# A change to a kernel

A Trainium2 kernel in raw Bass. Each change is traced through the code before it is run; then its result is given, and at the end why.

## The inputs

The reference program's inputs, by name, type and shape:

~~~text
L0_attn_a_x: float32 [8, 512, 128]
L0_attn_a_Wq: float32 [128, 128]
L0_attn_a_bq: float32 [128]
L0_attn_a_Wk: float32 [128, 128]
L0_attn_a_bk: float32 [128]
L0_attn_a_Wv: float32 [128, 128]
L0_attn_a_bv: float32 [128]
L0_attn_a_Wo: float32 [128, 128]
L0_attn_a_bo: float32 [128]
L0_attn_a_rel_emb: float32 [32, 16]
L0_attn_b_Wq: float32 [128, 128]
L0_attn_b_bq: float32 [128]
L0_attn_b_Wk: float32 [128, 128]
L0_attn_b_bk: float32 [128]
L0_attn_b_Wv: float32 [128, 128]
L0_attn_b_bv: float32 [128]
L0_attn_b_Wp: float32 [128, 128]
L0_attn_b_bp: float32 [128]
L0_ffn_gate_w: float32 [128, 8]
L0_ffn_gate_b: float32 [8]
L0_ffn_w1: float32 [8, 128, 512]
L0_ffn_b1: float32 [8, 512]
L0_ffn_w2: float32 [8, 512, 128]
L0_ffn_b2: float32 [8, 128]
L0_ffn_ws1: float32 [128, 512]
L0_ffn_bs1: float32 [512]
L0_ffn_ws2: float32 [512, 128]
L0_ffn_bs2: float32 [128]
~~~

## The kernel

This version passes the check below. Parts that the changes do not touch are left out, as marked.

~~~python
from contextlib import ExitStack
import concourse.bass as bass
from concourse import mybir
F32 = mybir.dt.float32
F32R = mybir.dt.float32r
BF16 = mybir.dt.bfloat16
F16 = mybir.dt.float16
ALU = mybir.AluOpType
ACT = mybir.ActivationFunctionType
AX = mybir.AxisListType
P = 128
NB, SEQ, D = 8, 512, 128
KB = SEQ // P
NBLK = NB * KB
H, HD = 16, 8
HH = H // 2
NGRP = H // 4
E, NE, HID = 8, 9, 512
HC = HID // P
# ... lines 20 to 23 left out
SCALE = float(HD) ** -0.5
PQ = [0, 0, 0, 1, 1, 2]
PK = [0, 1, 2, 0, 1, 0]
# ... lines 27 to 35 stand in the diff
ROWBANKS = [[(3, 0, 512)], [(2, 0, 384), (0, 384, 128)], [(1, 0, 256)]]
COLBANKS = [[(0, 0, 512)], [(1, 0, 384), (3, 384, 128)], [(2, 0, 256)]]
# ... lines 38 to 51 stand in the diff
    block = ctx.enter_context(nc.Block())
    rows = x.rearrange("b (k p) d -> p (b k) d", p=P)
    @block.sync
    def _(sp):
# ... lines 56 to 58 left out
    def _(pool):
# ... lines 60 to 66 left out
class RelativeTables:
    COPIES = 16
    def __init__(self, nc, c, given, psum, room):
        self.nc = nc
        self.rel_emb, self.onehot, self.scratch = given
        self.keyhigh = c.sb("keyhigh", [P, H, NEAR], BF16)
        self.keylow = c.sb("keylow", [P, H, NEAR], F16)
        self.rowbias = c.sb("rowbias", [P, H, SEQ], BF16)
        self.rel, self.far = room[0][0:BUCKETS, 0:H], room[1][0:H, 2 * NV:2 * NV + 1]
        self.hot = room[0][0:BUCKETS, H:H + 2 * NV].rearrange("b (t n) -> b t n", t=2)
        self.vec = room[1][0:H, 0:2 * NV].rearrange("h (t n) -> h t n", t=2)
        self.parts = room[2][0:H, 0:3 * NV // 2].bitcast(BF16).rearrange("h (t n) -> h t n", t=3)
        self.up, self.down = psum
        names = "rel_loaded vec_full vec_chain vec_ready stored row_spread key_spread far_zeroed"
        self.s = {n: c.sem(n) for n in names.split()}
# ... lines 82 to 84 left out
    def store(self, sp):
        sp.wait_ge(self.s["vec_ready"], 1)
        dst = self.scratch.rearrange("t h c n -> h t c n")
        for t in range(3):
            sp.dma_start(dst[:, t], self.parts[:, t, :].unsqueeze(1).broadcast_to([H, self.COPIES, NV])).then_inc(
                self.s["stored"], 16)
        sp.wait_ge(self.s["stored"], 48)
# ... lines 92 to 97 left out
    def spread_rows(self, sp):
        self.spread(sp, 2, self.rowbias, 2 * P, 2 * P, "row_spread")
# ... lines 100 to 106 left out
        for t, bank in enumerate((self.up, self.down)):
            self.nc.tensor.matmul(bank[0:H, 0:NV], self.rel, self.hot[:, t, :], start=True,
                                  stop=True).then_inc(self.s["vec_full"], 1)
    def make_vectors(self, dve):
        nc, vec, parts, done = self.nc, self.vec, self.parts, [0]
        def link(ins):
            done[0] += 1
            ins.then_inc(self.s["vec_chain"], 1)
            dve.wait_ge(self.s["vec_chain"], done[0])
        dve.wait_ge(self.s["vec_full"], 2)
        link(nc.vector.tensor_copy(self.far, self.up[0:H, NV - 1:NV]))
        for t, bank in enumerate((self.up, self.down)):
# ... lines 119 to 121 left out
        link(nc.vector.memset(vec[:, 1, 2 * P:], MASK))
        nc.vector.tensor_copy(parts[:, 2, :], vec[:, 1, :])
        link(nc.vector.tensor_copy(parts[:, 0, :], vec[:, 0, :]))
# ... lines 125 to 130 stand in the diff
    def keys_ready(self, pe):
        pe.wait_ge(self.s["key_spread"], 32 * P // self.COPIES)
# ... lines 133 to 137 left out
class CausalTables:
    def __init__(self, nc, c):
        self.nc = nc
        self.keymask = c.sb("keymask", [P, P], BF16)
        self.rowmask = c.sb("rowmask", [P, SEQ], BF16)
# ... lines 143 to 149 stand in the diff
        nc.gpsimd.memset(self.rowmask[:], 0.0).then_inc(self.zeroed, 1)
        pool.wait_ge(self.zeroed, 2)
        nc.gpsimd.affine_select(out=self.keymask[:], in_=self.keymask[:], compare_op=ALU.is_ge, fill=MASK, base=0,
# ... lines 153 to 162 left out
def attention(nc, name, resid, ident, identb, half_power, passed, w, relative, scratch, maxima, zeros, loaded):
    with ExitStack() as ctx:
        c = Core(nc, ctx, name)
        scale = 1.0 if relative else SCALE
        qs = [c.sb(f"qs{i}", [P, H, SEQ], BF16) for i in range(2)]
        ks = [c.sb(f"ks{i}", [P, H, SEQ], BF16) for i in range(2)]
        wt = {n: c.sb(n, [P, D]) for n in ("wq", "wk", "wv", "wo")}
# ... lines 170 to 173 left out
        meanvar = c.sb("meanvar", [P, KB, 2])
        var_eps = c.sb("var_eps", [P, KB])
# ... lines 176 to 181 stand in the diff
        vaug = [c.sb(f"vaug{i}", [P, KB, H, 32]) for i in range(2)]
        rowmax = c.sb("rowmax", [P, H, KB])
        mrest = c.sb("mrest", [P, 2, KB, HH])
# ... lines 185 to 191 left out
        row_ps = [c.bank(f"row{i}") for i in range(3)]
        col_ps = [c.bank(f"col{i}") for i in range(3)]
        out_ps = c.bank("out")
# ... lines 195 to 211 stand in the diff
        for b in range(-2, NB + 1):
# ... lines 213 to 227 left out
        def earlier(like, base, what, arg):
            before = uses[like - 1]
            at = [n for n, u in enumerate(before) if u[1:3] == (what, arg)][0]
            return base - len(before) + at
        def number_of(like, base, what, arg):
            return base + [n for n, u in enumerate(uses[like]) if u[1:3] == (what, arg)][0]
# ... lines 234 to 236 left out
        def _(sp):
            tables.load(sp)
            for n in ("wq", "wk", "wv", "wo"):
                sp.dma_start(wt[n][:], w[n]).then_inc(s["w_loaded"], 16)
            sp.dma_start(bias_q[:], w["bq"].unsqueeze(1)).then_inc(s["w_loaded"], 16)
# ... lines 242 to 251 stand in the diff
                    for first, stride, count in runs:
                        of = scratch[par, which, first:first + (count if stride else 1), :, heads, :]
# ... lines 254 to 261 stand in the diff
                sp.wait_ge(s["m_stored"], stored)
                sp.dma_start(qs[par][MROW:MROW + 3, HH * half:HH * (half + 1), :],
                             maxima[half].rearrange("(a h) q -> a h q", a=3)).then_inc(s["m_loaded"], 16)
            def step(b, like, base):
# ... lines 266 to 273 stand in the diff
                        for which in range(2):
# ... lines 275 to 281 stand in the diff
                    if like == -2:
                        sp.dma_start(zeros, qs[0][0:3, 0:HH, :]).then_inc(s["zeros_stored"], 16)
# ... lines 284 to 296 stand in the diff
        def _(pool):
            def step(b, like, base):
                if 0 <= like + 2 < NB:
# ... lines 300 to 309 left out
                    for part in range(2):
                        pool.wait_ge(s["part_q"], m * 3 + part + 1)
                        src, dst = ((qk32, rest), (rest, qk32))[part]
# ... lines 313 to 321 left out
                    ins.then_inc(s["bias_added"], 1)
            run(pool, step)
        @block.tensor
        def _(pe):
# ... lines 326 to 332 stand in the diff
                    for blk, col, width in held:
                        ins = nc.tensor.matmul(row_ps[i][:, col:col + width], qs[par][:, h, P * blk:P * (blk + 1)],
                                               ks[par][:, h, 0:width], start=True, stop=True)
                    ins.then_inc(s["row_full"], 1)
# ... lines 337 to 363 left out
            def use(u, number, b, par):
                _, what, arg, which = u
                n = batch_of(b, which)
                npar = (par + {"old": 1, "cur": 0, "new": 1, "new2": 0}[which]) % 2
                if not (isinstance(number, int) and number == 0):
                    pe.wait_ge(s["work_read"], number)
                if what == "turn_x":
                    pe.wait_ge(s["xn_ready"], n + 1)
# ... lines 372 to 378 stand in the diff
                                               start=True, stop=True)
                elif what == "turn_max":
                    pe.wait_ge(s["m_split"], 2 * n + arg + 1)
# ... lines 382 to 393 left out
                elif what == "project":
                    for k in range(KB):
                        ins = nc.tensor.matmul(work[:, P * k:P * (k + 1)], ctxT[:, P * k:P * (k + 1)], wt["wo"][:],
                                               start=True, stop=True)
# ... lines 398 to 403 stand in the diff
                    if 0 <= like < NB:
# ... lines 405 to 409 left out
                    if h in (4, 8, 12) and 0 <= like < NB:
# ... lines 411 to 422 stand in the diff
                    if h % 4 == 0:
                        act.wait_ge(s["pv_done"], b * NGRP + h // 4 - 1)
                for i in range(3):
                    act.wait_ge(s["col_full"], b * (3 * H) + 3 * h + i + 1)
# ... lines 427 to 432 left out
            def read(u, number, b, par):
                _, what, arg, which = u
                n = batch_of(b, which)
                npar = (par + {"old": 1, "cur": 0, "new": 1, "new2": 0}[which]) % 2
                if what not in ("turn_x", "q", "k", "turn_max", "turn_out"):
# ... lines 438 to 443 stand in the diff
                elif what == "k":
                    ins = nc.scalar.activation(qk32[1][:], work[:], ACT.Identity, bias=bias_k[:])
                elif what == "turn_max":
                    if not (isinstance(n, int) and n == 0 and arg == 0):
                        act.wait_ge(s["m_stored"], n * 32 + 16 * arg)
                    ins = nc.scalar.copy(mT[:], work[0:3 * HH, :].bitcast(BF16)[:, 0:SEQ])
                else:
# ... lines 451 to 457 stand in the diff
                    m = b + 2
                    if part == 0:
                        act.wait_ge(s["work_read"], number_of(like, base, "qk"[which], 0) + 1)
# ... lines 461 to 481 left out
        def _(dve):
            def norm_stats(m):
                for k in range(KB):
                    ins = nc.vector.bn_stats(stats[:, k, :], resid[:, bass.ds(m * KB + k, 1), :].squeeze(1))
                ins.then_inc(s["ln_stats"], 1)
                dve.wait_ge(s["ln_stats"], m + 1)
                if not (isinstance(m, int) and m == 0):
                    dve.wait_ge(s["ln_rstd"], m)
                settle(dve, passed["dve"])
                for k in range(KB):
                    ins = nc.vector.bn_aggr(meanvar[:, k, :], stats[:, k, :])
                ins.then_inc(s["ln_mv"], 1)
# ... lines 494 to 515 left out
                nc.vector.tensor_scalar(mparts[:, :, 0, :], src, -1.0, None, ALU.mult).then_inc(s["m_chain"], 1)
# ... lines 517 to 520 left out
                nc.vector.tensor_copy(mparts[:, :, 1, :], mrest[:, 0]).then_inc(s["m_chain"], 1)
                dve.wait_ge(s["m_chain"], at + 3)
                nc.vector.tensor_tensor(mrest[:, 1], mrest[:, 0], mparts[:, :, 1, :], ALU.subtract).then_inc(s["m_chain"], 1)
                dve.wait_ge(s["m_chain"], at + 4)
                nc.vector.tensor_copy(mparts[:, :, 2, :], mrest[:, 1]).then_inc(s["m_split"], 1)
            def read(u, number, b, par):
                _, what, arg, which = u
                n = batch_of(b, which)
                npar = (par + {"old": 1, "cur": 0, "new": 1, "new2": 0}[which]) % 2
                if what == "turn_ctx":
                    dve.wait_ge(s["work_full"], number + 1)
                    turned = work[:].rearrange("p (x c) -> p x c", c=32)
                    count = n * NGRP + arg
                    nc.vector.reciprocal(rsum[:], turned[:, :, HD]).then_inc(s["r_ready"], 1)
                    dve.wait_ge(s["r_ready"], count + 1)
                    inv = rsum[:].rearrange("p (k t) -> p k t", t=4)
                    ins = nc.vector.tensor_tensor(ctxn[:, :, 4 * arg:4 * arg + 4, :],
# ... lines 538 to 543 stand in the diff
                    ins = nc.vector.tensor_tensor(vaug[npar][:, :, :, 0:HD],
                                                  work[:].rearrange("p (k h d) -> p k h d", h=H, d=HD), bias, ALU.add)
                    ins.then_inc(s["work_read"], 1)
# ... lines 547 to 552 left out
            def rest_of_k(m, part):
                if 0 <= part < 2:
                    dve.wait_ge(s["part_k"], m * 3 + part + 1)
                    src, dst = ((qk32, rest), (rest, qk32))[part]
                    nc.vector.tensor_tensor(dst[1][:], src[1][:], qkp[1][:, part], ALU.subtract).then_inc(s["rest_k"], 1)
            def prepare():
                tables.make_vectors(dve)
                for v in vaug:
                    nc.vector.memset(v[:, :, :, HD:32], 0.0).then_inc(s["v_set"], 1)
# ... lines 562 to 569 stand in the diff
                    if loaded:
# ... lines 571 to 599 stand in the diff
        pick = c.sb("pick", [P, E, P], BF16)
# ... lines 601 to 607 left out
        xnT = [c.sb(f"xnT{i}", [P, SEQ]) for i in range(2)]
        logit = c.sb("logit", [P, NBLK, E])
        tri = c.sb("tri", [P, E, E])
        want = c.sb("want", [P, E + 1])
        beats = c.sb("beats", [P, NBLK, E, E])
        less = c.sb("less", [P, KB, E, E])
        margin = c.sb("margin", [P, NBLK, E])
        top2 = c.sb("top2", [P, 2, NBLK, E])
        prod = c.sb("prod", [P, 2, NBLK, E])
        top = c.sb("top", [P, 2, NBLK])
        gap, ratio, wsum = (c.sb(n, [P, NBLK]) for n in ("gap", "ratio", "wsum"))
        share = c.sb("share", [P, 2, NBLK])
        comb, crest, crest2 = (c.sb(n, [P, NBLK, E]) for n in ("comb", "crest", "crest2"))
        cparts = c.sb("cparts", [P, NBLK, 3, E], BF16)
# ... lines 622 to 626 left out
        hh, hl = ([c.sb(f"{n}{i}", [P, HC, SEQ], F32R) for i in range(2)] for n in ("hh", "hl"))
# ... lines 628 to 630 left out
        out_ps = [c.bank(f"out{i}") for i in range(2)]
        weight_ps, turn_ps = c.bank("weight"), c.bank("turn")
# ... lines 633 to 639 stand in the diff
        LAST = NE - 1
        LAG = 3
        def run(eng, turn):
# ... lines 643 to 649 left out
            for b in range(NB):
# ... lines 651 to 656 stand in the diff
        def _(sp):
            def load(e, like):
# ... lines 659 to 681 left out
        def _(pool):
# ... lines 683 to 691 left out
            def rank(b):
                count = 4 * b
                def link(ins):
                    nonlocal count
                    count += 1
                    ins.then_inc(s["rank_chain"], 1)
                    pool.wait_ge(s["rank_chain"], count)
                pool.wait_ge(s["compared"], b + 1)
                ge = beats[:, blocks(b)]
                link(nc.gpsimd.tensor_tensor(ge, ge, tri[:].unsqueeze(1).broadcast_to([P, KB, E, E]), ALU.mult))
                link(nc.gpsimd.tensor_tensor(less[:], ge, ge.rearrange("p k e f -> p k f e"), ALU.subtract))
                for n in (4, 2):
                    link(nc.gpsimd.tensor_tensor(less[:, :, :, 0:n], less[:, :, :, 0:n], less[:, :, :, n:2 * n], ALU.add))
                nc.gpsimd.tensor_tensor(margin[:, blocks(b), :], less[:, :, :, 0], less[:, :, :, 1], ALU.add).then_inc(s["ranked"], 1)
                pool.wait_ge(s["ranked"], b + 1)
            def rank_constants():
                nc.gpsimd.memset(tri[:], 1.0).then_inc(s["zeroed"], 1)
                for n in range(E + 1):
                    nc.gpsimd.memset(want[:, n:n + 1], float(n + 1 - E))
                pool.wait_ge(s["zeroed"], 1)
                nc.gpsimd.affine_select(out=tri[:], in_=tri[:], compare_op=ALU.is_gt, fill=0.0, base=0,
                                        pattern=[[1, E], [-1, E]], channel_multiplier=0).then_inc(s["made"], 1)
                pool.wait_ge(s["made"], 1)
            def broadcast_constants():
                nc.gpsimd.memset(pick[:].bitcast(F32), 0.0).then_inc(s["zeroed"], 1)
                nc.gpsimd.memset(combT[:].bitcast(F32), 0.0).then_inc(s["zeroed"], 1)
                pool.wait_ge(s["zeroed"], 3)
                for part in range(3):
                    pool.wait_ge(s["made"], part + 1)
                    nc.gpsimd.affine_select(out=pick[:], in_=pick[:], compare_op=ALU.not_equal, fill=1.0, base=-E * part,
                                            pattern=[[-1, E], [0, P]], channel_multiplier=1).then_inc(s["made"], 1)
# ... lines 723 to 729 left out
                nc.gpsimd.tensor_copy(w2h[par][:], w2[par][:]).then_inc(s["w_high"], 1)
# ... lines 731 to 733 left out
                nc.gpsimd.tensor_tensor(w1l[par][:], w1[par][:], w1h[par][:].bitcast(F32), ALU.subtract).then_inc(s["w_split"], 1)
                nc.gpsimd.tensor_tensor(w2l[par][:], w2[par][:], w2h[par][:].bitcast(F32), ALU.subtract).then_inc(s["w_split"], 1)
            def turn(e, like, b):
# ... lines 737 to 741 left out
                if b == 1 and like + 1 < NE:
# ... lines 743 to 762 stand in the diff
            def turn_x(b):
# ... lines 764 to 769 left out
            def gate(b):
# ... lines 771 to 773 left out
                for k in range(KB):
# ... lines 775 to 791 stand in the diff
                    pe.wait_ge(s["w_split"], 2 * e + 1)
                if like == 0:
                    pe.wait_ge(s["xl_ready"], b + 1)
                for k in range(HC):
# ... lines 796 to 800 left out
                    nc.tensor.matmul(hid_ps[k][:], w1l[par][:, cols], xh[:, tokens(b)], start=False,
                                     stop=True).then_inc(s["hid_full"], 1)
# ... lines 803 to 808 stand in the diff
                                     start=True, stop=True).then_inc(s["weight_full"], 1)
                if b == 0:
                    pe.wait_ge(s["w_split"], 2 * e + 2)
# ... lines 812 to 820 left out
            def turn_back(b):
# ... lines 822 to 824 left out
                for k in range(KB):
                    n = b * KB + k
                    ins = nc.tensor.transpose(turn_ps[:, P * k:P * (k + 1)], acc[:, P * n:P * (n + 1)], ident[:])
# ... lines 828 to 835 stand in the diff
                    output(e - 1, like - 1, NB - 1)
                if like == 0 and b + 2 < NB:
# ... lines 838 to 843 stand in the diff
            pe.wait_ge(s["gate_loaded"], 64)
# ... lines 845 to 851 left out
        def _(act):
# ... lines 853 to 867 left out
            def rounded(like, b, t, k):
                if k == 0 and not (like == 0 and b < 2):
                    act.wait_ge(s["out_full"], t - 1)
                act.wait_ge(s["gelu_done"], t * HC + k + 1)
                nc.scalar.copy(hh[b % 2][:, k, :], hid[k][:]).then_inc(s["h_high"], 1)
# ... lines 873 to 878 stand in the diff
                    nc.scalar.activation(hid[k][:], hid_ps[k][:], ACT.Gelu,
                                         bias=b1[:, bass.ds(e, 1), k:k + 1].squeeze(1)).then_inc(s["gelu_done"], 1)
# ... lines 881 to 885 left out
                elif like > 0:
# ... lines 887 to 901 stand in the diff
            bring(0)
# ... lines 903 to 907 left out
        def _(dve):
            def norm_stats(b):
                for k in range(KB):
                    ins = nc.vector.bn_stats(stats[:, b % 2, k, :], resid[:, KB * b + k, :])
                ins.then_inc(s["ln_stats"], 1)
                dve.wait_ge(s["ln_stats"], b + 1)
                for k in range(KB):
                    ins = nc.vector.bn_aggr(meanvar[:, b % 2, k, :], stats[:, b % 2, k, :])
                ins.then_inc(s["ln_mv"], 1)
# ... lines 917 to 925 left out
            def logits(b):
# ... lines 927 to 931 left out
                nc.vector.tensor_tensor(beats[:, blocks(b)], mine.unsqueeze(2).broadcast_to([P, KB, E, E]),
                                        mine.unsqueeze(3).broadcast_to([P, KB, E, E]), ALU.is_ge).then_inc(s["compared"], 1)
            chained = [0]
            def link(ins):
# ... lines 936 to 962 stand in the diff
                dve.wait_ge(s["out_full"], t + 1)
                if like == 0:
                    nc.vector.tensor_scalar(acc[:, tokens(b)], out_ps[b % 2][:], bias, None, ALU.add).then_inc(s["combined"], 1)
# ... lines 966 to 968 left out
                    dve.wait_ge(s["added"], t - NB - 1)
# ... lines 970 to 982 stand in the diff
                                            ALU.subtract).then_inc(s["h_split"], 1)
# ... lines 984 to 987 left out
                if like == 0:
                    if b + 1 < NB:
                        logits(b + 1)
                    if b + 4 < NB:
# ... lines 992 to 999 stand in the diff
            norm_stats(1)
# ... lines 1001 to 1004 left out
                nc.vector.tensor_tensor(left[0][:], whole[0][:], part[0][:].bitcast(F32), ALU.subtract).then_inc(s["w_split"], 1)
# ... lines 1006 to 1014 left out
def hybrid(nc, x, a, m, f, rel_emb, onehot, out):
    nc.disable_value_cache = True
    with ExitStack() as ctx:
        resid = ctx.enter_context(nc.sbuf_tensor("resid", [P, NBLK, D], F32))
        ident = ctx.enter_context(nc.sbuf_tensor("ident", [P, P], F32))
        identb = ctx.enter_context(nc.sbuf_tensor("identb", [P, P], BF16))
        half_power = ctx.enter_context(nc.sbuf_tensor("half_power", [P, KB], F32))
        zeros = nc.dram_tensor("zeros", (3, HH, SEQ), BF16, kind="Internal").ap()
        scratch = nc.dram_tensor("qk_parts", (2, 2, 3, HD, H, SEQ), BF16, kind="Internal").ap()
# ... lines 1024 to 1042 left out
def kernel(**inputs):
# ... lines 1044 to 1048 left out
    def given(name, a):
        a = np.ascontiguousarray(a)
        arrays[f"in_{name}"] = a
        return nc.dram_tensor(f"in_{name}", a.shape, mybir.dt.from_np(a.dtype), kind="ExternalInput").ap()
# ... lines 1053 to 1075 left out
~~~

## The check

Each version is built for the chip and then run in the instruction-level simulator with its race detector on. The run must end, and the outputs must be finite and agree with the reference within bounds. A version can fail by a data race, a semaphore race, a deadlock, NaN or inf, wrong values, a read of memory that it has not written, or a refusal by the build. The simulator fills memory that was never written with NaN and refuses most reads of bytes that still belong to an earlier tile. The race detector takes semaphore waits and drains, with what follows from them, as order. Queue order serves between TensorE's matmuls and transposes, except in the row-tile case below; on another engine it does not order a compute instruction's write after an earlier compute instruction's read, whatever the distance. It also counts as data races, when nothing orders them, two engines on one PSUM bank and 32-partition quadrant, reads included; two matmuls from different row tiles of one tiling mode into one bank and quadrant; and two Pool instructions in which different Q7 cores both read or both write the same 16 partitions, the cores being counted from each operand's start partition. A wait on an engine's compute instruction covers its earlier compute instructions. Most reads of SBUF or PSUM bytes last written under another tensor's name are refused, padding included.

## Change 1, to the kernel above

~~~diff
--- before.py
+++ after.py
@@ -27,9 +27,11 @@
 NTERM = len(PQ)
 QRUNS = [(0, 0, 3), (1, 0, 2), (2, 0, 1)]
 KRUNS = [(0, 1, 3), (0, 1, 2), (0, 0, 1)]
+HALF_DMAS = len(QRUNS + KRUNS) + 1
 MROW = 96
 FAR = 113
 NEAR = P + FAR - 1
+TWO_ONES = float.fromhex("0x1.007f00p+0")
 NPB = 8
 PW = SEQ + (SEQ - P) + P + (SEQ - 2 * P)
 PCOL = {0: (0, 0), 1: (SEQ, P), 3: (2 * SEQ - P, 3 * P), 2: (2 * SEQ, 2 * P)}
@@ -38,14 +40,22 @@
 def settle(eng, passed):
     eng.sem_inc(passed, 1)
 class Core:
-    def __init__(self, nc, ctx, prefix):
-        self.nc, self.ctx, self.prefix = nc, ctx, prefix
+    def __init__(self, nc, ctx, prefix, clear=False):
+        self.nc, self.ctx, self.prefix, self.sems = nc, ctx, prefix, [] if clear else None
+        if clear:
+            ctx.callback(self.clear)
+    def clear(self):
+        self.nc.clear_and_free_semaphores(self.sems)
+        self.nc.all_engine_barrier()
     def sb(self, name, shape, dt=F32):
         return self.ctx.enter_context(self.nc.sbuf_tensor(f"{self.prefix}_{name}", shape, dt))
     def bank(self, name, dt=F32):
         return self.ctx.enter_context(self.nc.psum_tensor(f"{self.prefix}_{name}_ps", [P, 2048 // (4 if dt == F32 else 2)], dt))
     def sem(self, name):
-        return self.ctx.enter_context(self.nc.semaphore(f"{self.prefix}_{name}"))
+        if self.sems is None:
+            return self.ctx.enter_context(self.nc.semaphore(f"{self.prefix}_{name}"))
+        self.sems.append(self.nc.alloc_semaphore(f"{self.prefix}_{name}"))
+        return self.sems[-1]
 def load_constants(nc, ctx, x, resid, ident, identb, half_power, loaded):
     c = Core(nc, ctx, "init")
     zeroed, made = c.sem("zeroed"), c.sem("made")
@@ -125,6 +135,8 @@
         low = parts[:, 1, :].bitcast(F16)
         link(nc.vector.tensor_tensor(low, vec[:, 0, :], parts[:, 0, :], ALU.subtract))
         nc.vector.memset(low[:, 0:P - 1], 0.0).then_inc(self.s["vec_ready"], 1)
+    def banks_free(self, pe):
+        pe.wait_ge(self.s["vec_chain"], 2)
     def rows_ready(self, dve):
         dve.wait_ge(self.s["row_spread"], 16 * P // self.COPIES)
         dve.wait_ge(self.s["far_zeroed"], 1)
@@ -143,7 +155,7 @@
         self.zeroed, self.made = c.sem("mask_zeroed"), c.sem("mask_made")
     def load(self, sp):
         pass
-    store = spread_rows = spread_keys = look_up = make_vectors = load
+    store = spread_rows = spread_keys = look_up = make_vectors = banks_free = load
     def zero_far(self, pool):
         nc = self.nc
         nc.gpsimd.memset(self.keymask[:], 0.0).then_inc(self.zeroed, 1)
@@ -176,6 +188,8 @@
         rstd = c.sb("rstd", [P, KB])
         xn = c.sb("xn", [P, KB, D])
         xnT = [c.sb(f"xnT{i}", [P, SEQ]) for i in range(2)]
+        xh, xl = c.sb("xh", [P, SEQ], F32R), c.sb("xl", [P, SEQ], F32R)
+        wh, wl = ({n: c.sb(n + m, [P, D], F32R) for n in ("wq", "wk")} for m in "hl")
         qk32 = [c.sb(f"qk32_{i}", [P, SEQ]) for i in range(2)]
         rest = [c.sb(f"rest{i}", [P, SEQ]) for i in range(2)]
         qkp = [c.sb(f"qkp{i}", [P, 3, SEQ], BF16) for i in range(2)]
@@ -195,17 +209,17 @@
         work = c.bank("work")
         tables = RelativeTables(nc, c, relative, row_ps[0:2], prob) if relative else CausalTables(nc, c)
         names = ("w_loaded zeros_stored q_set k_set v_set bq_scaled ln_stats ln_mv ln_eps ln_rstd xn_ready part_q part_k rest_q rest_k "
-                 "scr_written half0_loaded half1_loaded row_full row_read m_chain m_split m_stored m_loaded col_full exp_done "
-                 " pv_done out_read work_full work_read r_ready bias_added").split()
+                 "scr_written half0_loaded0 half1_loaded0 half0_loaded1 half1_loaded1 row_full row_read m_chain m_split m_stored m_loaded col_full exp_done "
+                 " pv_done out_read work_full work_read r_ready bias_added w_high w_split xl_ready").split()
         s = {n: c.sem(n) for n in names}
         block = ctx.enter_context(nc.Block())
-        SLOTS = [(1, "turn_ctx", 3, "old"), (2, "turn_max", 1, "cur"), (3, "turn_out", 0, "old"), (4, "project", 0, "old"),
-                 (5, "turn_ctx", 0, "cur"), (6, "turn_x", 0, "new2"), (7, "q", 0, "new2"), (8, "k", 0, "new2"),
-                 (9, "turn_ctx", 1, "cur"), (10, "turn_max", 0, "new"), (11, "v", 0, "new"), (13, "turn_ctx", 2, "cur")]
+        SLOTS = [(1, "turn_ctx", 3, "old"), (2, "turn_out", 0, "old"), (3, "project", 0, "old"), (4, "turn_x", 0, "new2"),
+                 (5, "turn_max", 1, "cur"), (6, "q", 0, "new2"), (7, "k", 0, "new2"), (8, "turn_ctx", 0, "cur"),
+                 (9, "turn_ctx", 1, "cur"), (10, "v", 0, "new"), (11, "turn_max", 0, "new"), (13, "turn_ctx", 2, "cur")]
         def valid(b, which):
             n = {"old": b - 1, "cur": b, "new": b + 1, "new2": b + 2}[which]
             return 0 <= n < NB
-        EARLY = 6
+        EARLY = 4
         uses = {b: sorted((u[0] - EARLY * (b < 0 and u[3] == "new2"),) + u[1:] for u in SLOTS if valid(b, u[3]))
                 for b in range(-2, NB + 1)}
         first_use, total = {}, 0
@@ -242,10 +256,7 @@
             sp.dma_start(bias_k[:], w["bk"].unsqueeze(1)).then_inc(s["w_loaded"], 16)
             sp.dma_start(bias_v[:], w["bv"].partition_broadcast(P)).then_inc(s["w_loaded"], 16)
             sp.dma_start(bias_o[:], w["bo"].partition_broadcast(P)).then_inc(s["w_loaded"], 16)
-            tables.store(sp)
-            tables.spread_rows(sp)
             def load_half(m, par, half):
-                sp.dma_start(qs[par][MROW:MROW + 3, HH * half:HH * (half + 1), :], zeros).then_inc(s[f"half{half}_loaded"], 16)
                 heads = slice(HH * half, HH * (half + 1))
                 for which, (dst, runs) in enumerate(((qs[par], QRUNS), (ks[par], KRUNS))):
                     t = 0
@@ -254,8 +265,10 @@
                         if not stride:
                             of = of.broadcast_to([count, HD, HH, SEQ])
                         of = of.rearrange("t d h n -> t d (h n)")
-                        sp.dma_start(dst[HD * t:HD * (t + count), heads, :], of).then_inc(s[f"half{half}_loaded"], 16)
+                        sp.dma_start(dst[HD * t:HD * (t + count), heads, :], of).then_inc(s[f"half{half}_loaded{par}"], 16)
                         t += count
+            def clear_max(par, half):
+                sp.dma_start(qs[par][MROW:MROW + 3, HH * half:HH * (half + 1), :], zeros).then_inc(s[f"half{half}_loaded{par}"], 16)
             def load_max(number, par, half, stored):
                 sp.wait_ge(s["work_read"], number + 1)
                 sp.dma_start(maxima[half], mT[:]).then_inc(s["m_stored"], 16)
@@ -266,8 +279,6 @@
                 par = like % 2
                 if 0 <= like < NB:
                     load_max(number_of(like, base, "turn_max", 1), par, 1, b * 32 + 32)
-                if 0 <= like + 1 < NB:
-                    load_max(number_of(like, base, "turn_max", 0), 1 - par, 0, b * 32 + 48)
                 if 0 <= like + 2 < NB:
                     m = b + 2
                     for part in range(3):
@@ -275,7 +286,6 @@
                             sp.wait_ge(s[f"part_{'qk'[which]}"], m * 3 + part + 1)
                             sp.dma_start(scratch[par, which, part].rearrange("d h n -> h d n"),
                                          qkp[which][:, part]).then_inc(s["scr_written"], 16)
-                    sp.wait_ge(s["scr_written"], (m + 1) * 96)
                     if like < 0:
                         sp.wait_ge(s["q_set"], like + 3)
                         sp.wait_ge(s["k_set"], like + 3)
@@ -284,13 +294,23 @@
                         sp.wait_ge(s["zeros_stored"], 16)
                     if like >= 0:
                         sp.wait_ge(s["col_full"], b * (3 * H) + 3 * HH)
+                    clear_max(par, 0)
+                    sp.wait_ge(s["scr_written"], (m + 1) * 96)
                     load_half(m, par, 0)
+                    if like == -2:
+                        tables.store(sp)
+                        tables.spread_rows(sp)
+                if 0 <= like < NB - 1:
+                    load_max(number_of(like, base, "turn_max", 0), 1 - par, 0, b * 32 + 48)
                 if 0 <= like + 2 < NB:
                     if like >= 0:
                         sp.wait_ge(s["col_full"], b * (3 * H) + 3 * H)
-                    load_half(b + 2, par, 1)
+                    clear_max(par, 1)
+                    load_half(m, par, 1)
                 if like == -2:
                     tables.spread_keys(sp)
+                if like == -1:
+                    load_max(number_of(like, base, "turn_max", 0), 1 - par, 0, 16)
             run(sp, step)
             sp.wait_ge(s["w_loaded"], 128)
         @block.gpsimd
@@ -326,7 +346,7 @@
             pe.wait_ge(s["w_loaded"], 128)
             def rows(n, par, h):
                 if h % HH == 0:
-                    pe.wait_ge(s[f"half{h // HH}_loaded"], (n + 1) * ((len(QRUNS + KRUNS) + 1) * 16))
+                    pe.wait_ge(s[f"half{h // HH}_loaded{par}"], (n - par) * (HALF_DMAS * 8) + HALF_DMAS * 16)
                 for i, held in enumerate(ROWBANKS):
                     if not (isinstance(n, int) and n == 0 and h == 0):
                         pe.wait_ge(s["row_read"], n * (3 * H) + 3 * (h - 1) + i + 1)
@@ -372,7 +392,12 @@
                     for k in range(KB):
                         ins = nc.tensor.transpose(work[:, P * k:P * (k + 1)], xn[:, k, :], ident[:])
                 elif what in "qk":
-                    ins = nc.tensor.matmul(work[:], wt["w" + what][:], xnT[npar][:], start=True, stop=True)
+                    if what == "q":
+                        if isinstance(n, int) and n == 0:
+                            pe.wait_ge(s["w_split"], 2)
+                        pe.wait_ge(s["xl_ready"], n + 1)
+                    for m, (left, right) in enumerate(((wh, xh), (wh, xl), (wl, xh))):
+                        ins = nc.tensor.matmul(work[:], left["w" + what][:], right[:], start=(m == 0), stop=(m == 2))
                 elif what == "v":
                     for k in range(KB):
                         ins = nc.tensor.matmul(work[:, P * k:P * (k + 1)], xnT[npar][:, P * k:P * (k + 1)], wt["wv"][:],
@@ -398,6 +423,8 @@
                 ins.then_inc(s["work_full"], 1)
             def step(b, like, base):
                 par = like % 2
+                if like == -1:
+                    tables.banks_free(pe)
                 if like == 0:
                     tables.keys_ready(pe)
                 for h in range(H):
@@ -411,12 +438,14 @@
                         values(b, par, h // 4 - 1)
                     for u, number in work_uses(like, base, h):
                         use(u, number, b, par)
-                    if like == -2 and h == 0:
+                    if like == -2 and h == 2:
                         tables.look_up(pe)
             run(pe, step)
         @block.scalar
         def _(act):
             act.wait_ge(s["w_loaded"], 128)
+            for n in ("wq", "wk"):
+                nc.scalar.copy(wh[n][:], wt[n][:]).then_inc(s["w_high"], 1)
             act.wait_ge(s["bq_scaled"], 1)
             def probabilities(b, h):
                 if h >= NPB or not (isinstance(b, int) and b == 0):
@@ -438,6 +467,7 @@
                     return
                 act.wait_ge(s["work_full"], number + 1)
                 if what == "turn_x":
+                    nc.scalar.copy(xh[:], work[:])
                     ins = nc.scalar.copy(xnT[npar][:], work[:])
                 elif what == "q":
                     ins = nc.scalar.activation(qk32[0][:], work[:], ACT.Identity, bias=bias_qs[:], scale=scale)
@@ -451,7 +481,7 @@
                     ins = nc.scalar.copy(ctxT[:], work[:])
                 ins.then_inc(s["work_read"], 1)
             def round_part(b, like, base, h):
-                for which, first in ((0, 7), (1, 8)):
+                for which, first in ((0, 6), (1, 7)):
                     part = h - first + EARLY * (like < 0)
                     if not 0 <= part < 3:
                         continue
@@ -538,6 +568,9 @@
                                                   turned.rearrange("p (k t) c -> p k t c", t=4)[:, :, :, 0:HD],
                                                   inv.unsqueeze(3).broadcast_to([P, KB, 4, HD]), ALU.mult)
                     ins.then_inc(s["work_read"], 1)
+                elif what == "turn_x":
+                    dve.wait_ge(s["work_read"], number + 1)
+                    nc.vector.tensor_tensor(xl[:], xnT[npar][:], xh[:].bitcast(F32), ALU.subtract).then_inc(s["xl_ready"], 1)
                 elif what == "v":
                     dve.wait_ge(s["work_full"], number + 1)
                     bias = bias_v[:].rearrange("p (h d) -> p h d", d=HD).unsqueeze(1).broadcast_to([P, KB, H, HD])
@@ -562,8 +595,7 @@
                 dve.wait_ge(s["v_set"], 2)
                 for v in vaug:
                     nc.vector.memset(v[:, :, :, HD:HD + 1], 1.0).then_inc(s["v_set"], 1)
-                nc.vector.memset(ks[1][:], 1.0).then_inc(s["k_set"], 1)
-            nc.vector.memset(ks[0][:], 1.0).then_inc(s["k_set"], 1)
+                nc.vector.memset(ks[1][:].bitcast(F32), TWO_ONES).then_inc(s["k_set"], 1)
             def step(b, like, base):
                 par = like % 2
                 if like < 0:
@@ -571,29 +603,37 @@
                         dve.wait_ge(loaded[like + 2], 16)
                     norm_stats(b + 2)
                     norm(b + 2)
-                if 0 <= like < NB:
+                if like == -2:
+                    dve.wait_ge(s["w_high"], 2)
+                    for n in ("wq", "wk"):
+                        nc.vector.tensor_tensor(wl[n][:], wt[n][:], wh[n][:].bitcast(F32), ALU.subtract).then_inc(s["w_split"], 1)
+                if like == NB - 1:
                     split_max(b, 1, earlier(like, base, "turn_max", 0))
                 for h in range(H):
                     if like == -1 and h == 0:
                         tables.rows_ready(dve)
                     if 0 <= like + 1 < NB:
                         maxima(b + 1, h)
+                    if h == 3 and 0 <= like < NB - 1:
+                        split_max(b, 1, earlier(like, base, "turn_max", 0))
                     if h == 9 and 0 <= like + 1 < NB:
                         split_max(b + 1, 0, number_of(like, base, "turn_max", 1) if like >= 0 else None)
+                    if h == 1 and 0 <= like and like + 2 < NB:
+                        norm_stats(b + 2)
                     if h == 2 and 0 <= like and like + 2 < NB:
-                        norm_stats(b + 2)
-                    if h == 4 and 0 <= like and like + 2 < NB:
                         norm(b + 2)
                     for u, number in work_uses(like, base, h):
                         read(u, number, b, par)
                     if 0 <= like + 2 < NB:
-                        rest_of_k(b + 2, h - 8 + EARLY * (like < 0))
+                        rest_of_k(b + 2, h - 7 + EARLY * (like < 0))
+                    if like == -2 and h == 0:
+                        nc.vector.memset(ks[0][:].bitcast(F32), TWO_ONES).then_inc(s["k_set"], 1)
                 if like == -2:
                     prepare()
             run(dve, step)
 def ffn(nc, name, resid, ident, identb, half_power, passed, w, out=None):
     with ExitStack() as ctx:
-        c = Core(nc, ctx, name)
+        c = Core(nc, ctx, name, clear=out is None)
         xh, xl = c.sb("xh", [P, NBLK * P], F32R), c.sb("xl", [P, NBLK * P], F32R)
         acc = c.sb("acc", [P, NBLK * P])
         combT = c.sb("combT", [P, NBLK * P], BF16)
@@ -633,7 +673,7 @@
         logit_ps = weight_ps[:, 0:KB * E]
         names = ("gate_loaded w0_loaded w1_loaded w_high w_split  zeroed made ln_stats ln_mv ln_eps "
                  "ln_rstd xn_ready turned xnT_ready xh_ready xl_ready logit_full logit_read rank_chain ranked top_chain "
-                 "compared gap_ready ratio_ready parts_ready comb_full comb_read hid_full gelu_done h_high h_split out_full weight_full "
+                 "compared gap_ready ratio_ready parts_ready comb_read hid_full gelu_done h_high h_split out_full weight_full "
                  "weight_read combined added resid_added").split() + (["out_stored"] if out is not None else [])
         s = {n: c.sem(n) for n in names}
         block = ctx.enter_context(nc.Block())
@@ -651,6 +691,9 @@
                 turn(LAST, LAST, b)
         def tokens(b):
             return slice(SEQ * b, SEQ * (b + 1))
+        RATIOS = [(0, NB - 1), (1, 0)]
+        def halves(j):
+            return slice(NBLK // 2 * j, NBLK // 2 * (j + 1))
         def blocks(b):
             return slice(KB * b, KB * (b + 1))
         @block.sync
@@ -743,20 +786,20 @@
                     high(e + 1, like + 1)
                     low(e + 1, like + 1)
                 if like == 0:
-                    if b == 2:
-                        broadcast_constants()
-                    for n in ((), (), (), (0,), (1, 2), (3, 4), (5, 6), (7,))[b]:
-                        rank(n)
+                    if 3 <= b < 7:
+                        rank(2 * b - 6)
+                        rank(2 * b - 5)
                 else:
                     pool.wait_ge(s["combined"], e * NB + b + 1)
                     nc.gpsimd.tensor_tensor(acc[:, tokens(b)], acc[:, tokens(b)], scaled[b % 2][:], ALU.add).then_inc(s["added"], 1)
+            rank_constants()
             rstds(0)
             rstds(1)
             low_part(0)
             rstds(2)
             low_part(1)
             rstds(3)
-            rank_constants()
+            broadcast_constants()
             run(pool, turn)
         @block.tensor
         def _(pe):
@@ -775,17 +818,14 @@
                     ins = nc.tensor.matmul(logit_ps[:, E * k:E * (k + 1)], xnT[b % 2][:, P * k:P * (k + 1)], gate_w[:],
                                            start=True, stop=True)
                 ins.then_inc(s["logit_full"], 1)
-            def turn_comb():
-                pe.wait_ge(s["parts_ready"], 1)
-                for t in range(NBLK // 8):
-                    bank = (turn_ps, weight_ps)[t % 2]
-                    if t >= 2:
-                        pe.wait_ge(s["comb_read"], t - 1)
-                    for k in range(8):
-                        ins = nc.tensor.transpose(bank[0:3 * E, P // 2 * k:P // 2 * (k + 1)].bitcast(BF16),
-                                                  cparts[:, 8 * t + k].rearrange("p a e -> p (a e)"), identb[:])
-                    ins.then_inc(s["comb_full"], 1)
-                pe.wait_ge(s["comb_read"], NBLK // 8)
+            def turn_comb(n):
+                pe.wait_ge(s["parts_ready"], n // 2 + 1)
+                if n > 0:
+                    pe.wait_ge(s["comb_read"], n)
+                for k in range(8):
+                    ins = nc.tensor.transpose(turn_ps[0:3 * E, P // 2 * k:P // 2 * (k + 1)].bitcast(BF16),
+                                              cparts[:, 8 * n + k].rearrange("p a e -> p (a e)"), identb[:])
+                ins.then_inc(s["turned"], 1)
             def hidden(e, like, b):
                 par, t = like % 2, e * NB + b
                 if b == 0:
@@ -803,6 +843,8 @@
             def output(e, like, b):
                 par, t = like % 2, e * NB + b
                 if like > 0:
+                    if like == 1 and b % 2 == 0:
+                        pe.wait_ge(s["comb_read"], b // 2 + 1)
                     if not (like == 1 and b == 0):
                         pe.wait_ge(s["weight_read"], t - NB)
                     nc.tensor.matmul(weight_ps[:], pick[:, bass.ds(e - 1, 1), :].squeeze(1), combT[:, tokens(b)],
@@ -828,8 +870,6 @@
                 ins.then_inc(s["turned"], 1)
             def turn(e, like, b):
                 hidden(e, like, b)
-                if like == 1 and b == 1:
-                    turn_comb()
                 if b > 0:
                     output(e, like, b - 1)
                 elif like > 0:
@@ -838,6 +878,8 @@
                     turn_x(b + 2)
                 if like == 0 and b + 1 < NB:
                     gate(b + 1)
+                if like == 1 and b < NBLK // 8:
+                    turn_comb(b)
                 if like == LAST and b >= LAG:
                     turn_back(b - LAG)
             turn_x(0)
@@ -873,6 +915,10 @@
             def turn(e, like, b):
                 t = e * NB + b
                 for k in range(HC):
+                    if (like, b) in RATIOS and k == 2:
+                        half = RATIOS.index((like, b))
+                        act.wait_ge(s["gap_ready"], half + 1)
+                        nc.scalar.activation(ratio[:, halves(half)], gap[:, halves(half)], ACT.Exp).then_inc(s["ratio_ready"], 1)
                     act.wait_ge(s["hid_full"], t * HC + k + 1)
                     if not (like == 0 and b == 0):
                         act.wait_ge(s["h_split"], t * HC - HC + k + 1)
@@ -887,15 +933,11 @@
                     broadcast(e - 1, like - 1, NB - 1)
                 if like == 0 and b + 2 < NB:
                     bring(b + 2)
-                if like == 0 and b == NB - 1:
-                    act.wait_ge(s["gap_ready"], 1)
-                    nc.scalar.activation(ratio[:], gap[:], ACT.Exp).then_inc(s["ratio_ready"], 1)
-                if like == 1 and b == 0:
+                if like == 1 and b < NBLK // 8:
                     act.wait_ge(s["zeroed"], 3)
-                    for n in range(NBLK // 8):
-                        act.wait_ge(s["comb_full"], n + 1)
-                        nc.scalar.copy(combT[0:3 * E, 8 * P * n:8 * P * (n + 1)],
-                                       (turn_ps, weight_ps)[n % 2][0:3 * E, :].bitcast(BF16)).then_inc(s["comb_read"], 1)
+                    act.wait_ge(s["turned"], NB + b + 1)
+                    nc.scalar.copy(combT[0:3 * E, 8 * P * b:8 * P * (b + 1)],
+                                   turn_ps[0:3 * E, :].bitcast(BF16)).then_inc(s["comb_read"], 1)
             act.wait_ge(s["w0_loaded"], 32)
             nc.scalar.copy(w1h[0][:], w1[0][:]).then_inc(s["w_high"], 1)
             nc.scalar.copy(w2h[0][:], w2[0][:]).then_inc(s["w_high"], 1)
@@ -936,27 +978,32 @@
                 chained[0] += 1
                 ins.then_inc(s["top_chain"], 1)
                 dve.wait_ge(s["top_chain"], chained[0])
-            def top_gap():
-                dve.wait_ge(s["ranked"], NB)
+            HB = NBLK // 2
+            def top_gap(half):
+                at = halves(half)
+                dve.wait_ge(s["ranked"], NB // 2 * (half + 1))
                 for r in range(2):
-                    ins = nc.vector.tensor_tensor(top2[:, r], margin[:], want[:, r:r + E].unsqueeze(1).broadcast_to([P, NBLK, E]),
+                    ins = nc.vector.tensor_tensor(top2[:, r, at], margin[:, at], want[:, r:r + E].unsqueeze(1).broadcast_to([P, HB, E]),
                                                   ALU.is_equal)
                 link(ins)
-                link(nc.vector.tensor_tensor(prod[:], top2[:], logit[:].unsqueeze(1).broadcast_to([P, 2, NBLK, E]), ALU.mult))
-                link(nc.vector.tensor_reduce(top[:], prod[:], AX.X, ALU.add))
-                nc.vector.tensor_tensor(gap[:], top[:, 1], top[:, 0], ALU.subtract).then_inc(s["gap_ready"], 1)
-            def shares():
-                dve.wait_ge(s["ratio_ready"], 1)
-                link(nc.vector.tensor_scalar(wsum[:], ratio[:], 1.0, None, ALU.add))
-                link(nc.vector.reciprocal(share[:, 0], wsum[:]))
-                link(nc.vector.tensor_tensor(share[:, 1], ratio[:], share[:, 0], ALU.mult))
-                link(nc.vector.tensor_tensor(prod[:], top2[:], share[:].unsqueeze(3).broadcast_to([P, 2, NBLK, E]), ALU.mult))
-                link(nc.vector.tensor_tensor(comb[:], prod[:, 0], prod[:, 1], ALU.add))
-                link(nc.vector.tensor_copy(cparts[:, :, 0, :], comb[:]))
-                link(nc.vector.tensor_tensor(crest[:], comb[:], cparts[:, :, 0, :], ALU.subtract))
-                link(nc.vector.tensor_copy(cparts[:, :, 1, :], crest[:]))
-                link(nc.vector.tensor_tensor(crest2[:], crest[:], cparts[:, :, 1, :], ALU.subtract))
-                nc.vector.tensor_copy(cparts[:, :, 2, :], crest2[:]).then_inc(s["parts_ready"], 1)
+                link(nc.vector.tensor_tensor(prod[:, :, at], top2[:, :, at],
+                                             logit[:, at].unsqueeze(1).broadcast_to([P, 2, HB, E]), ALU.mult))
+                link(nc.vector.tensor_reduce(top[:, :, at], prod[:, :, at], AX.X, ALU.add))
+                nc.vector.tensor_tensor(gap[:, at], top[:, 1, at], top[:, 0, at], ALU.subtract).then_inc(s["gap_ready"], 1)
+            def shares(half):
+                at = halves(half)
+                dve.wait_ge(s["ratio_ready"], half + 1)
+                link(nc.vector.tensor_scalar(wsum[:, at], ratio[:, at], 1.0, None, ALU.add))
+                link(nc.vector.reciprocal(share[:, 0, at], wsum[:, at]))
+                link(nc.vector.tensor_tensor(share[:, 1, at], ratio[:, at], share[:, 0, at], ALU.mult))
+                link(nc.vector.tensor_tensor(prod[:, :, at], top2[:, :, at],
+                                             share[:, :, at].unsqueeze(3).broadcast_to([P, 2, HB, E]), ALU.mult))
+                link(nc.vector.tensor_tensor(comb[:, at], prod[:, 0, at], prod[:, 1, at], ALU.add))
+                link(nc.vector.tensor_copy(cparts[:, at, 0, :], comb[:, at]))
+                link(nc.vector.tensor_tensor(crest[:, at], comb[:, at], cparts[:, at, 0, :], ALU.subtract))
+                link(nc.vector.tensor_copy(cparts[:, at, 1, :], crest[:, at]))
+                link(nc.vector.tensor_tensor(crest2[:, at], crest[:, at], cparts[:, at, 1, :], ALU.subtract))
+                nc.vector.tensor_copy(cparts[:, at, 2, :], crest2[:, at]).then_inc(s["parts_ready"], 1)
             def combine(e, like, b):
                 t = e * NB + b
                 bias = b2[:, bass.ds(e, 1)]
@@ -970,13 +1017,11 @@
                 nc.vector.scalar_tensor_tensor(scaled[b % 2][:], out_ps[b % 2][:], bias, weight[b % 2][:], ALU.add,
                                                ALU.mult).then_inc(s["combined"], 1)
             def add_back(b):
-                dve.wait_ge(s["turned"], NB + b + 1)
+                dve.wait_ge(s["turned"], NB + NBLK // 8 + b + 1)
                 rows = resid[:, blocks(b), :].rearrange("p k d -> p (k d)")
                 nc.vector.tensor_tensor(rows, turn_ps[:], rows, ALU.add).then_inc(s["resid_added"], 1)
             def turn(e, like, b):
                 t = e * NB + b
-                if like == 1 and b == 0:
-                    shares()
                 for k in range(HC):
                     dve.wait_ge(s["h_high"], t * HC + k + 1)
                     nc.vector.tensor_tensor(hl[b % 2][:, k, :], hid[k][:], hh[b % 2][:, k, :].bitcast(F32),
@@ -992,8 +1037,10 @@
                         norm_stats(b + 4)
                     if b + 3 < NB:
                         norm(b + 3)
-                if like == 0 and b == NB - 1:
-                    top_gap()
+                if like == 0 and b >= NB - 2:
+                    top_gap(b - NB + 2)
+                if (like, b) in RATIOS:
+                    shares(RATIOS.index((like, b)))
                 if like == LAST and b >= LAG:
                     add_back(b - LAG)
             norm_stats(0)
~~~

### Trace

1. Hunks in order.
   - Constants `HALF_DMAS`, `TWO_ONES`.
   - `Core` with `clear`: ffn semaphores cleared together.
   - `banks_free` waits `vec_chain` 2.
   - New `xh, xl, wh, wl` (F32R).
   - Semaphores `half{h}_loaded{par}`, `w_high`, `w_split`, `xl_ready`.
   - `SLOTS` reordered, `EARLY` 4.
   - SP: table stores, zero DMAs and `load_max` moved.
   - PE: `rows` count, split q/k products, `look_up` at h 2.
   - ACT: `wh`, `xh`, `round_part` starts.
   - DVE: `xl`, `wl`, `ks` memsets as fp32, `split_max` and norm moved.
   - ffn: routing in two halves (`top_gap`, `shares`, `turn_comb`), `comb_full` replaced by `turned`, Pool constants at the start.

2. `TWO_ONES` = 0x1.007f00: the 24 printed fraction bits drop the last, giving 0x003f80, so the word is 0x3f803f80, two bf16 ones. `ks[...]` has even rows of 512 bf16, so the F32 view is 256 words. `k_set` is 1 for `ks[0]` (like -2, h 0) and 2 for `ks[1]` (`prepare`); SP waits `like + 3`, so 1 then 2. Closed.

3. Half loads. Each half gets 1 clear + 3 q runs + 3 k runs = 7 DMAs = 112. `(n - par) * 56 + 112`: n=0 gives 112, n=1 par 1 gives 112, n=2 gives 224, n=7 gives 336+112=448 = 4 rounds. Can a later increment satisfy an earlier wait? `clear_max(par, 0)` for b+2 follows `col_full` of b, after PE passed the rows wait of b. The Trainium skill's DMA page warns that only the full count proves landing, and PE waits the full multiple.

4. `clear_max` now precedes the `scr_written` wait. It touches rows 96..98, still behind `q_set`, `zeros_stored` and `col_full`; the loads write rows 0..47. The scratch read stays behind `scr_written`. Closed.

5. `load_max` stores: 16 for batch 0 half 0 (end of like -1), then 32, 48 at like 0, and so on, the last 256 at like 7. ACT waits `n*32 + 16*arg` before `mT`; order arg 1 (slot 5), arg 0 (slot 11) matches. Could SP block? In step b the slot-5 transfer comes first, then the parts from h 6, the half-0 columns, slot 11, then all columns. Columns 8..15 need only slot 5's load, already issued.

6. `split_max(b, 1)` now runs after `maxima(b+1, 0..3)`. Those write heads 0..3 of `rowmax`; the split reads heads 8..15. It precedes turn_max at slot 5, which PE holds by `m_split` 2b+2. `earlier(0, ..)` finds batch 0's turn_max 0 in `uses[-1]`. At like 7 no maxima follow and the split stays in front. Closed.

7. Tables. Earlier, rows of like -1 came after `store`, hence after `vec_ready`. Now `load_half` precedes `store`, so does PE overwrite `row_ps` while DVE reads them? `banks_free` waits `vec_chain` 2. The `far` copy is link 1; lines 119 to 121 decide whether one link covers both bank reads. They are left out. One link after the loop would make 2 sufficient; nothing printed contradicts it. `store` waits `vec_ready` from `prepare` at the end of DVE's -2, which needs only PE's h 2 `look_up`; no cycle.

8. q/k split. ACT writes `xh`, then `xnT`, increments `work_read`; DVE waits it, writes `xl`, increments `xl_ready` once per batch; PE q waits n+1. Does ACT overwrite `xh` too soon? It waits the next turn_x's `work_full`, behind the previous q and k on PE, whose q waited for DVE's `xl` read. `xl` rewriting has the same chain. `wl` waits `w_high` 2, which lies behind `w_loaded`; PE waits `w_split` 2 once. Three products accumulate in one group, `start` only on the first, output 512 fp32 in one bank. Operands are SBUF F32R, 128 partitions. Closed.

9. Slots. q at 6 and k at 7 match `round_part` 6, 7 and `rest_of_k` 7; early ones at 2 and 3 match too. Norm at 2 precedes project at 3 as before (4 and 4), and turn_x at 4 waits `xn_ready`. turn_ctx 0 at 8 comes after group 1's values on PE; ACT's evacuation of `out_ps` and its guard are in left-out lines, so any buffer reuse there is not visible.

10. SBUF: new 2×2048 + 4×512 = 6144 bytes. Known large tiles: `qs/ks` 65536, `vaug` 16384, `resid` 16384, `rowbias` 16384; `prob` shapes are left out, so the total cannot be formed.

11. ffn ranks: b=3..6 give (0,1),(2,3),(4,5),(6,7), 4 links each as `count = 4*b` needs. DVE computes `logits(7)` in turn 6 before `top_gap(0)`, which waits `ranked` 4 (Pool turn 4). `top_gap(1)` in turn 7 waits 8. ACT at (0,7) k 2 waits `gap_ready` 1, from DVE turn 6; at (1,0) it waits 2, from DVE turn 7. `shares(0)` follows `top_gap(1)`, `shares(1)` ends (1,0). No mutual wait. Halves are blocks 0..15 and 16..31, disjoint in `prod`, `top`, `share`.

12. `turn_comb(n)`: n=0,1 need `parts_ready` 1, n=2,3 need 2; blocks 8n..8n+7 agree. Eight transposes fill 8×64 words of `turn_ps`. ACT waits `turned` 9..12; `add_back` waits 13..20. Output b waits `comb_read` b//2+1, and columns 512b lie in that 1024 chunk. Output 6 waits 4, so `turn_back` finds the bank read. First write of `weight_ps` after the logits: `comb_read` 1 implies `turned` 9, `parts_ready` 1, and thus all DVE logit reads.

13. Does the ffn constant move disturb counts? `zeroed` is 1 then 3, `made` 1 then 2, 3, 4, in the old order on Pool. `combT` is zeroed before ACT's copy through `zeroed` 3. Closed.

14. `clear` is registered first, so it runs after the block's exit, followed by an all-engine barrier; the weight loads have consumers on the page. Whether block exit synchronises is the builder's matter, and no visible wait is contradicted.

15. Every printed chain closes. The riskiest access is PE's rows into `row_ps[1]` at like -1, held by `pe.wait_ge(self.s["vec_chain"], 2)`, then the `out_ps` evacuation against the later turn_ctx 0. A pass is forecast, with a data race as the remaining danger.

Verdict before the run: it passes the check (chance of passing: 77 in 100).

### Result

The version passed the check.

## Why change 1 passed

A near version failed with a semaphore race:

~~~text
SemaphoreRace: SP (I-84) increments semaphore 104:a_rel_loaded from 0 to 16 but is not ordered after Pool (I-80), which cleared it: on hardware the increment may land before that and be discarded.
~~~

From that version to this one (the hunks that bear on the fault; 7 others are left out):

~~~diff
--- before.py
+++ after.py
@@ -41,9 +41,11 @@
     eng.sem_inc(passed, 1)
 class Core:
-    def __init__(self, nc, ctx, prefix):
-        self.nc, self.ctx, self.prefix, self.sems = nc, ctx, prefix, []
-        ctx.callback(self.clear)
+    def __init__(self, nc, ctx, prefix, clear=False):
+        self.nc, self.ctx, self.prefix, self.sems = nc, ctx, prefix, [] if clear else None
+        if clear:
+            ctx.callback(self.clear)
     def clear(self):
         self.nc.clear_and_free_semaphores(self.sems)
+        self.nc.all_engine_barrier()
     def sb(self, name, shape, dt=F32):
         return self.ctx.enter_context(self.nc.sbuf_tensor(f"{self.prefix}_{name}", shape, dt))
@@ -51,4 +53,6 @@
         return self.ctx.enter_context(self.nc.psum_tensor(f"{self.prefix}_{name}_ps", [P, 2048 // (4 if dt == F32 else 2)], dt))
     def sem(self, name):
+        if self.sems is None:
+            return self.ctx.enter_context(self.nc.semaphore(f"{self.prefix}_{name}"))
         self.sems.append(self.nc.alloc_semaphore(f"{self.prefix}_{name}"))
         return self.sems[-1]
@@ -628,5 +634,5 @@
 def ffn(nc, name, resid, ident, identb, half_power, passed, w, out=None):
     with ExitStack() as ctx:
-        c = Core(nc, ctx, name)
+        c = Core(nc, ctx, name, clear=out is None)
         xh, xl = c.sb("xh", [P, NBLK * P], F32R), c.sb("xl", [P, NBLK * P], F32R)
         acc = c.sb("acc", [P, NBLK * P])
~~~

The place that could most easily have broken is semaphore reuse between phases. The change makes an ffn `Core` without `out` call `clear_and_free_semaphores`, so a later phase may receive a number that was just cleared. Other engines must not increment it before the clear lands. `self.nc.all_engine_barrier()`, directly after the clear, orders every engine behind it.

The near version registered `ctx.callback(self.clear)` for every `Core` and had no barrier. Its message names Pool I-80 clearing semaphore 104, then SP I-84 raising it as `a_rel_loaded` from 0 to 16 without order. The clear was likely that of the "init" `Core`, whose number the attention phase reused; the call lines are left out. By the message SP's increment is not ordered after Pool's clear, so the increment could land first and be discarded.

This version adds the barrier and limits clearing to `clear=out is None` in `ffn`. Init and attention take `nc.semaphore` contexts again. Which of the two edits alone would suffice is not run.

The rule comes from the message: an increment must be ordered after the clear. The Trainium skill's architecture page agrees that engines run in parallel and synchronise only through semaphores. The other new orders hold through waits, such as `xl_ready` before the q product and `comb_read` before `weight_ps` is rewritten. A pass in the simulator leaves the chip unproven.

The trace in hindsight. The forecast was right. Steps 3, 7, 8, 11 and 12 carried it by following waits, and their recounted numbers stand: 112 per half load, 448 for batch 7, `turned` 9 to 12 and then 13 to 20. Step 14 came nearest to the real risk: it named the barrier, but did not ask whether a cleared number is reused by another engine's first increment. Step 7 rested on left-out lines for link 2, step 6 on the unprinted head order of `rowmax`, and step 9 on the unprinted guard of `out_ps`. The pass settles those three and block exit for the simulator only.

To carry over. When a change clears and frees semaphores between phases, check that the first increment of a reused number on every other engine, a DMA's included, is ordered after the clear, for instance by an all-engine barrier behind it.
